# A change to a kernel

A Trainium2 kernel in Tile. Each change is traced through the code before it is run; then its result is given, and at the end why.

## The inputs

From the reference program:

~~~python
kernel_name = 'mk_prb_d1_jaxref_r4_9d34b8'
_drawn_inputs = setup_inputs
def setup_inputs(seed: int=0):
    np.random.seed(seed)
    _w = jnp.asarray
    def _L0_attn_setup():
        import jax, jax.numpy as jnp
        import numpy as np
        B, L, C, H, W = (4, 1024, 256, 16, 128)
        D = C // H
        STRIDE = W // 2
        def _local_attention(x, w_qkv, b_qkv, w_out, b_out):
            b, l, c = x.shape
            pad = -l % W
            x = jnp.pad(x, ((0, 0), (0, pad), (0, 0)))
            lp = l + pad
            qkv = (x @ w_qkv + b_qkv).reshape(b, lp, 3, H, D).transpose(2, 0, 3, 1, 4)
            q, k, v = (qkv[0], qkv[1], qkv[2])
            nw = (lp - W) // STRIDE + 1
            idx = jnp.arange(nw)[:, None] * STRIDE + jnp.arange(W)[None, :]
            qw = q[:, :, idx, :]
            kw = k[:, :, idx, :]
            vw = v[:, :, idx, :]
            scores = jnp.einsum('bhnqd,bhnkd->bhnqk', qw, kw) / jnp.sqrt(jnp.float32(D))
            probs = jax.nn.softmax(scores, axis=-1)
            ow = jnp.einsum('bhnqk,bhnkd->bhnqd', probs, vw)
            o = ow.transpose(0, 2, 3, 1, 4).reshape(b, nw * W, c)
            o = o @ w_out + b_out
            return o[:, :l, :]
        key = jax.random.key(seed)
        k0, k1, k2 = jax.random.split(key, 3)
        s = 0.02
        return {'x': jax.random.normal(k0, (B, L, C), jnp.float32), 'w_qkv': jax.random.normal(k1, (C, 3 * C), jnp.float32) * s, 'b_qkv': jnp.zeros((3 * C,), jnp.float32), 'w_out': jax.random.normal(k2, (C, C), jnp.float32) * s, 'b_out': jnp.zeros((C,), jnp.float32)}
    _L0_attn_in = _L0_attn_setup()
    def _L0_ffn_setup():
        import jax, jax.numpy as jnp
        import numpy as np
        TOP_K = 2
        key = jax.random.key(seed)
        k1, k2, k3, k4 = jax.random.split(key, 4)
        B, T, D, H, E = (2, 512, 256, 512, 8)
        x = jax.random.normal(k1, (B, T, D), dtype=jnp.float32)
        w12 = jax.random.normal(k2, (E, 2 * H, D), dtype=jnp.float32) * D ** (-0.5)
        w3 = jax.random.normal(k3, (E, D, H), dtype=jnp.float32) * H ** (-0.5)
        gate_w = jax.random.normal(k4, (E, D), dtype=jnp.float32) * D ** (-0.5)
        return {'x': x, 'w12': w12, 'w3': w3, 'gate_w': gate_w}
    _L0_ffn_in = _L0_ffn_setup()
    _d = {'L0_attn_x': _L0_attn_in['x'], 'L0_attn_w_qkv': _L0_attn_in['w_qkv'], 'L0_attn_b_qkv': _L0_attn_in['b_qkv'], 'L0_attn_w_out': _L0_attn_in['w_out'], 'L0_attn_b_out': _L0_attn_in['b_out'], 'L0_ffn_w12': _L0_ffn_in['w12'], 'L0_ffn_w3': _L0_ffn_in['w3'], 'L0_ffn_gate_w': _L0_ffn_in['gate_w']}
    _x0 = _d['L0_attn_x']
    _d['L0_attn_x'] = jax.random.normal(jax.random.fold_in(jax.random.key(seed), 1), (8, 512, 256), dtype=_x0.dtype)
    del _x0
    return _d
def setup_inputs(seed=0):
    import zlib
    import numpy as np
    out = dict(_drawn_inputs(seed))
    spreads = {'L0_attn_b_qkv': (0.0, 0.285), 'L0_attn_b_out': (0.0, 0.1)}
    factors = {'L0_attn_w_qkv': 7.014}
    for name, (base, spread) in spreads.items():
        noise = np.random.default_rng([zlib.crc32(name.encode()), seed]).standard_normal(out[name].shape)
        drawn = base * np.exp(spread * noise) if base else spread * noise
        out[name] = jnp.asarray(drawn.astype(out[name].dtype))
    for name, factor in factors.items():
        out[name] = (out[name] * factor).astype(out[name].dtype)
    return out
~~~

## The kernel

This version passes the check below.

~~~python
from contextlib import ExitStack
import concourse.bass as bass
import concourse.tile as tile
from concourse import mybir
from concourse.masks import make_identity
from concourse._compat import with_exitstack
F32 = mybir.dt.float32
I32 = mybir.dt.int32
AF = mybir.ActivationFunctionType
ALU = mybir.AluOpType
AX = mybir.AxisListType
PSUM = bass.MemoryType.PSUM
DRAM = bass.MemoryType.DRAM
PE = mybir.EngineType.PE
P = 128
B, L, C = 8, 512, 256
HEADS, D = 16, 16
W, STRIDE = 128, 64
NWIN = L // W
LQ = (NWIN - 1) * STRIDE + W
E, FF = 8, 512
KC = C // P
FC = FF // P
NT = L // P
HP = 32
NJ = P // HP
NG = HEADS // NJ
VW = 18
EPS = 1e-5
MASKED = -1e38
TT = B * NT
SLOTS = 2 * TT + E - 1
W3AT = KC * 2 * FF
EW = W3AT + FC * C
FIRST = 6
SCAN = 16
@with_exitstack
def tile_attn_moe_block(
    ctx: ExitStack,
    tc: tile.TileContext,
    x: bass.AP,
    w_qk: bass.AP,
    b_qk: bass.AP,
    w_v: bass.AP,
    b_v: bass.AP,
    w_out: bass.AP,
    b_out: bass.AP,
    w12t: bass.AP,
    w3t: bass.AP,
    gate_wt: bass.AP,
    out: bass.AP,
):
    nc = tc.nc
    const = ctx.enter_context(tc.tile_pool(name="const", bufs=1))
    res = ctx.enter_context(tc.tile_pool(name="res", bufs=1))
    small = ctx.enter_context(tc.tile_pool(name="small", bufs=2))
    k4 = ctx.enter_context(tc.tile_pool(name="k4", bufs=2))
    k5 = ctx.enter_context(tc.tile_pool(name="k5", bufs=4))
    k2 = ctx.enter_context(tc.tile_pool(name="k2", bufs=9))
    k1 = ctx.enter_context(tc.tile_pool(name="k1", bufs=12))
    ps_h = ctx.enter_context(tc.tile_pool(name="ps_h", bufs=4, space=PSUM))
    ps_m = ctx.enter_context(tc.tile_pool(name="ps_m", bufs=2, space=PSUM))
    ps_y = ctx.enter_context(tc.tile_pool(name="ps_y", bufs=2, space=PSUM))
    dram = ctx.enter_context(tc.tile_pool(name="dram", bufs=1, space=DRAM))
    xg = dram.tile([SLOTS * P, C], F32, name="xg")
    yg = dram.tile([SLOTS * P, C], F32, name="yg")
    rd = [dram.tile([NT, P, C], F32, tag=f"rd{b}", name=f"rd{b}") for b in range(B)]
    wall = res.tile([P, E * EW], F32, name="wall")
    x_all = wall[:, : TT * C].rearrange("p (t c) -> p t c", c=C)
    xn_all = wall[:, 5 * EW : 5 * EW + TT * C].rearrange("p (t c) -> p t c", c=C)
    xnT = [res.tile([P, KC, LQ], F32, tag=f"xnT{b}", name=f"xnT{b}") for b in range(B)]
    for b in range(B):
        nc.sync.dma_start(
            out=x_all[:, b * NT : (b + 1) * NT, :],
            in_=x[b].rearrange("(t p) c -> p t c", p=P),
        )
    zero = const.tile([P, C], F32, name="zero")
    nc.gpsimd.memset(zero, 0.0)
    nc.sync.dma_start(
        out=xg.rearrange("(i p) c -> p i c", p=P),
        in_=zero.unsqueeze(1).to_broadcast([P, SLOTS, C]),
    )
    gw = const.tile([P, KC, E], F32, name="gw")
    nc.gpsimd.dma_start(out=gw, in_=gate_wt.rearrange("(k p) e -> p k e", p=P))
    wqk = const.tile([P, KC, 2, NG, P], F32, name="wqk")
    nc.gpsimd.dma_start(
        out=wqk, in_=w_qk.rearrange("(k p) s g m -> p k s g m", p=P)
    )
    wv = const.tile([P, KC, HEADS * VW], F32, name="wv")
    nc.gpsimd.dma_start(out=wv, in_=w_v.rearrange("(k p) m -> p k m", p=P))
    wo = const.tile([P, KC, C], F32, name="wo")
    nc.gpsimd.dma_start(out=wo, in_=w_out.rearrange("(k p) c -> p k c", p=P))
    bqk = const.tile([P, 2 * NG], F32, name="bqk")
    nc.gpsimd.dma_start(out=bqk, in_=b_qk)
    bv = const.tile([P, HEADS * VW], F32, name="bv")
    nc.gpsimd.dma_start(out=bv, in_=b_v.partition_broadcast(P))
    bo = const.tile([P, C], F32, name="bo")
    nc.gpsimd.dma_start(out=bo, in_=b_out.partition_broadcast(P))
    ident = const.tile([P, P], F32, name="ident")
    make_identity(nc, ident)
    eps = const.tile([P, 1], F32, name="eps")
    nc.gpsimd.memset(eps, EPS)
    order = const.tile([P, E], F32, name="order")
    for e in range(E):
        nc.gpsimd.memset(order[:, e : e + 1], float(e - E))
    order_b = order.unsqueeze(1).to_broadcast([P, TT, E])
    mpads = []
    for i in range(2):
        mpad = const.tile([P, NG, P], F32, tag=f"mpad{i}", name=f"mpad{i}")
        nc.gpsimd.memset(mpad, 0.0)
        mpads.append(mpad)
    ones = const.tile([P, P], F32, name="ones")
    nc.gpsimd.memset(ones, 1.0)
    earlier = const.tile([P, P], F32, name="earlier")
    nc.gpsimd.affine_select(
        out=earlier,
        in_=ones,
        compare_op=ALU.is_gt,
        fill=0.0,
        base=0,
        pattern=[[1, P]],
        channel_multiplier=-1,
    )
    counti = const.tile([P, SLOTS], I32, name="counti")
    nc.gpsimd.iota(counti, pattern=[[1, SLOTS]], base=0, channel_multiplier=0)
    count = const.tile([P, SLOTS], F32, name="count")
    nc.gpsimd.tensor_copy(count, counti)
    scores = ps_y.tile([P, TT, E], F32, tag="y", name="scores")
    def prologue(b):
        xt = x_all[:, b * NT : (b + 1) * NT, :]
        xn = xn_all[:, b * NT : (b + 1) * NT, :]
        mv = small.tile([P, NT, 2], F32, tag="mv", name="mv")
        for t in range(NT):
            st = small.tile([P, 6], F32, tag="st", name="st")
            nc.vector.bn_stats(st, xt[:, t, :])
            nc.vector.bn_aggr(mv[:, t, :], st)
        rstd = small.tile([P, NT], F32, tag="rstd", name="rstd")
        nc.scalar.activation(rstd, mv[:, :, 1], AF.Sqrt, bias=eps)
        nc.vector.reciprocal(rstd, rstd)
        for t in range(NT):
            nc.vector.tensor_scalar(
                xn[:, t, :],
                xt[:, t, :],
                mv[:, t, 0:1],
                rstd[:, t : t + 1],
                ALU.subtract,
                ALU.mult,
            )
        rest = k4.tile([P, KC, L], F32, tag="k4", name="xnTall")
        for k in range(KC):
            pt = ps_h.tile([P, L], F32, tag="h", name="pt")
            for t in range(NT):
                nc.tensor.transpose(
                    pt[:, t * P : (t + 1) * P], xn[:, t, k * P : (k + 1) * P], ident
                )
            nc.scalar.copy(rest[:, k, :], pt)
        nc.gpsimd.tensor_copy(xnT[b], rest[:, :, :LQ])
        for t in range(NT):
            for k in range(KC):
                nc.tensor.matmul(
                    scores[:, b * NT + t, :],
                    rest[:, k, t * P : (t + 1) * P],
                    gw[:, k, :],
                    start=(k == 0),
                    stop=(k == KC - 1),
                )
    def over_e(t):
        return t.unsqueeze(2).to_broadcast([P, TT, E])
    desk = [
        wall[:, TT * C + i * TT * E : TT * C + (i + 1) * TT * E].rearrange(
            "p (t e) -> p t e", e=E
        )
        for i in range(6)
    ]
    idx = [const.tile([P, TT], I32, tag=f"idx{i}", name=f"idx{i}") for i in range(2)]
    p1 = const.tile([P, TT], F32, name="p1")
    p2 = const.tile([P, TT], F32, name="p2")
    expert = const.tile([P, SLOTS], I32, name="expert")
    def route():
        s, hit, one1, rest, one2, both = desk
        m1 = small.tile([P, TT], F32, tag="m1", name="m1")
        m2 = small.tile([P, TT], F32, tag="m2", name="m2")
        first = small.tile([P, TT], F32, tag="first", name="first")
        def first_best(sc, m, one):
            nc.vector.tensor_reduce(m, sc, AX.X, ALU.max)
            nc.vector.tensor_tensor(hit, sc, over_e(m), ALU.is_ge)
            nc.vector.tensor_tensor(hit, hit, order_b, ALU.mult)
            nc.vector.tensor_reduce(first, hit, AX.X, ALU.min)
            nc.vector.tensor_tensor(one, order_b, over_e(first), ALU.is_equal)
        nc.vector.tensor_copy(s, scores)
        first_best(s, m1, one1)
        nc.vector.scalar_tensor_tensor(rest, one1, MASKED, s, ALU.mult, ALU.add)
        first_best(rest, m2, one2)
        nc.vector.tensor_tensor(both, one1, one2, ALU.add)
        scan = []
        for i in range(2):
            t = const.tile([P, SCAN + TT, E], F32, tag=f"scan{i}", name=f"scan{i}")
            nc.gpsimd.memset(t[:, :SCAN, :], 0.0)
            scan.append(t)
        nc.vector.tensor_copy(scan[0][:, SCAN:, :], both)
        step, a = 1, 0
        while step < TT:
            nc.vector.tensor_tensor(
                scan[1 - a][:, SCAN:, :],
                scan[a][:, SCAN:, :],
                scan[a][:, SCAN - step : SCAN + TT - step, :],
                ALU.add,
            )
            step, a = 2 * step, 1 - a
        pr = ps_m.tile([P, TT + 1, E], F32, tag="m", name="rank")
        nc.tensor.matmul(
            pr.rearrange("p t e -> p (t e)"),
            ones,
            scan[a][:, SCAN - 1 :, :].rearrange("p t e -> p (t e)"),
            start=True,
            stop=False,
            skip_group_check=True,
        )
        nc.tensor.matmul(
            pr[:, :TT, :].rearrange("p t e -> p (t e)"),
            earlier,
            both.rearrange("p t e -> p (t e)"),
            start=False,
            stop=True,
            skip_group_check=True,
        )
        nc.vector.tensor_tensor(p2, m2, m1, ALU.subtract)
        nc.scalar.activation(p2, p2, AF.Exp)
        nc.vector.tensor_scalar(p1, p2, 1.0, None, ALU.add)
        nc.vector.reciprocal(p1, p1)
        nc.vector.tensor_tensor(p2, p2, p1, ALU.mult)
        full = small.tile([P, E, TT], F32, tag="full", name="full", bufs=1)
        nc.vector.scalar_tensor_tensor(
            full,
            count[:, :TT].unsqueeze(1).to_broadcast([P, E, TT]),
            float(P),
            pr[:, TT, :].unsqueeze(2).to_broadcast([P, E, TT]),
            ALU.mult,
            ALU.is_lt,
        )
        tiles = [
            const.tile([P, E + E], F32, tag=f"tiles{i}", name=f"tiles{i}")
            for i in range(2)
        ]
        for t in tiles:
            nc.gpsimd.memset(t[:, :E], 0.0)
        nc.vector.tensor_reduce(tiles[0][:, E:], full, AX.X, ALU.add)
        step, i = 1, 0
        while step < E:
            nc.vector.tensor_tensor(
                tiles[1 - i][:, E:],
                tiles[i][:, E:],
                tiles[i][:, E - step : 2 * E - step],
                ALU.add,
            )
            step, i = 2 * step, 1 - i
        base = tiles[i][:, E - 1 : 2 * E - 1]
        slot = hit
        nc.vector.scalar_tensor_tensor(
            slot,
            base.unsqueeze(1).to_broadcast([P, TT, E]),
            float(P),
            pr[:, :TT, :],
            ALU.mult,
            ALU.add,
        )
        for one, ix in ((one1, idx[0]), (one2, idx[1])):
            nc.vector.tensor_tensor(one, one, slot, ALU.mult)
            nc.vector.tensor_reduce(first, one, AX.X, ALU.add)
            nc.vector.tensor_copy(ix, first)
        ge = small.tile([P, SLOTS, E - 1], F32, tag="ge", name="ge", bufs=1)
        nc.vector.tensor_tensor(
            ge,
            count.unsqueeze(2).to_broadcast([P, SLOTS, E - 1]),
            base[:, 1:].unsqueeze(1).to_broadcast([P, SLOTS, E - 1]),
            ALU.is_ge,
        )
        ef = small.tile([P, SLOTS], F32, tag="ef", name="ef", bufs=1)
        nc.vector.tensor_reduce(ef, ge, AX.X, ALU.add)
        nc.vector.tensor_scalar(expert, ef, float(EW), None, ALU.mult)
    def dispatch():
        for t in range(TT):
            for ix in idx:
                nc.gpsimd.indirect_dma_start(
                    out=xg,
                    out_offset=bass.IndirectOffsetOnAxis(ap=ix[:, t : t + 1], axis=0),
                    in_=xn_all[:, t, :],
                    in_offset=None,
                )
    def load_experts():
        for e in range(E):
            at = e * EW
            nc.sync.dma_start(
                out=wall[:, at : at + W3AT].rearrange("p (k h) -> p k h", k=KC),
                in_=w12t[e].rearrange("(k p) h -> p k h", p=P),
            )
            nc.sync.dma_start(
                out=wall[:, at + W3AT : at + EW].rearrange("p (k c) -> p k c", k=FC),
                in_=w3t[e].rearrange("(k p) c -> p k c", p=P),
            )
    def attention(b):
        xb = k4.tile([P, NT, C], F32, tag="k4", name=f"xb{b}")
        nc.sync.dma_start(out=xb, in_=x[b].rearrange("(t p) c -> p t c", p=P))
        nc.gpsimd.tensor_tensor(
            xb, xb, bo.unsqueeze(1).to_broadcast([P, NT, C]), ALU.add
        )
        qT = k5.tile([P, NG, LQ], F32, tag="k5", name=f"qT{b}")
        kT = k5.tile([P, NG, LQ], F32, tag="k5", name=f"kT{b}")
        for g in range(NG):
            for side, dst in ((0, qT), (1, kT)):
                pq = ps_m.tile([P, 512], F32, tag="m", name="pq")
                for k in range(KC):
                    nc.tensor.matmul(
                        pq[:, :LQ],
                        wqk[:, k, side, g, :],
                        xnT[b][:, k, :],
                        start=(k == 0),
                        stop=(k == KC - 1),
                    )
                bias = bqk[:, side * NG + g : side * NG + g + 1]
                if side == 0:
                    nc.vector.tensor_scalar(
                        dst[:, g, :], pq[:, :LQ], bias, D**-0.5, ALU.add, ALU.mult
                    )
                else:
                    nc.scalar.activation(
                        dst[:, g, :], pq[:, :LQ], AF.Identity, bias=bias
                    )
                yield
        for n in range(NWIN):
            yield from window(b, n, qT, kT, xb)
    def window(b, n, qT, kT, xb):
        w0 = n * STRIDE
        pv = ps_m.tile([P, 512], F32, tag="m", name="pval")
        for k in range(KC):
            nc.tensor.matmul(
                pv[:, : HEADS * VW],
                xnT[b][:, k, w0 : w0 + W],
                wv[:, k, :],
                start=(k == 0),
                stop=(k == KC - 1),
            )
        v = k1.tile([P, HEADS, VW], F32, tag="k1", name="v")
        nc.vector.tensor_tensor(
            v.rearrange("p h d -> p (h d)"), pv[:, : HEADS * VW], bv, ALU.add
        )
        yield
        mpad = mpads[b % 2]
        for j in range(NJ):
            rows = slice(j * HP, (j + 1) * HP)
            sc = ps_h.tile([P, NG, W], F32, tag="h", name="sc")
            for g in range(NG):
                nc.tensor.matmul(
                    sc[:, g, :],
                    qT[rows, g, w0 : w0 + W],
                    kT[rows, g, w0 : w0 + W],
                    start=True,
                    stop=True,
                )
            nc.vector.tensor_reduce(
                mpad[:, :, j * HP + D], sc, AX.X, ALU.max, negate=True
            )
            yield
        pm = ps_m.tile([P, 512], F32, tag="m", name="pm")
        for g in range(NG):
            nc.tensor.transpose(pm[:, g * P : (g + 1) * P], mpad[:, g, :], ident)
        qa = k2.tile([P, NG, W], F32, tag="k2", name="qa")
        nc.vector.tensor_tensor(
            qa, pm.rearrange("p (g q) -> p g q", g=NG), qT[:, :, w0 : w0 + W], ALU.add
        )
        yield
        prs = []
        for j in range(NJ):
            rows = slice(j * HP, (j + 1) * HP)
            st = ps_h.tile([P, NG, W], F32, tag="h", name="scT")
            for g in range(NG):
                nc.tensor.matmul(
                    st[:, g, :],
                    kT[rows, g, w0 : w0 + W],
                    qa[rows, g, :],
                    start=True,
                    stop=True,
                )
            pr = k2.tile([P, NG, W], F32, tag="k2", name="pr")
            nc.scalar.activation(pr, st, AF.Exp)
            prs.append(pr)
            yield
        po = ps_y.tile([P, 512], F32, tag="y", name="po")
        pw = po[:, : HEADS * VW].rearrange("p (h d) -> p h d", h=HEADS)
        for j in range(NJ):
            for g in range(NG):
                h = g * NJ + j
                nc.tensor.matmul(
                    pw[:, h, :], prs[j][:, g, :], v[:, h, :], start=True, stop=True
                )
        rden = small.tile([P, HEADS], F32, tag="rden", name="rden")
        nc.vector.reciprocal(rden, pw[:, :, D])
        o = k1.tile([P, HEADS, D], F32, tag="k1", name="o")
        nc.vector.tensor_tensor(
            o, pw[:, :, :D], rden.unsqueeze(2).to_broadcast([P, HEADS, D]), ALU.mult
        )
        yield
        pt = ps_y.tile([P, 512], F32, tag="y", name="pot")
        of = o.rearrange("p h d -> p (h d)")
        for k in range(KC):
            nc.tensor.transpose(
                pt[:, k * P : (k + 1) * P], of[:, k * P : (k + 1) * P], ident
            )
        oT = k1.tile([P, KC, W], F32, tag="k1", name="oT")
        nc.scalar.copy(oT.rearrange("p k q -> p (k q)"), pt[:, : KC * W])
        yield
        pp = ps_y.tile([P, 512], F32, tag="y", name="pp")
        for k in range(KC):
            nc.tensor.matmul(
                pp[:, :C], oT[:, k, :], wo[:, k, :], start=(k == 0), stop=(k == KC - 1)
            )
        r = k1.tile([P, C], F32, tag="k1", name="r")
        nc.vector.tensor_tensor(r, pp[:, :C], xb[:, n, :], ALU.add)
        nc.sync.dma_start(out=rd[b][n], in_=r)
        yield
    def fetch(i):
        g = k1.tile([P, C], F32, tag="k1", name="xgt")
        nc.sync.dma_start(out=g, in_=xg[i * P : (i + 1) * P, :])
        return g
    def turn(g):
        pt = ps_m.tile([P, 512], F32, tag="m", name="pxg")
        for k in range(KC):
            nc.tensor.transpose(
                pt[:, k * P : (k + 1) * P], g[:, k * P : (k + 1) * P], ident
            )
        gT = k1.tile([P, KC, P], F32, tag="k1", name="xgT")
        nc.scalar.copy(gT.rearrange("p k t -> p (k t)"), pt[:, : KC * P])
        return gT
    def hidden(gT, at):
        ph = []
        for half in range(2):
            p = ps_h.tile([P, FF], F32, tag="h", name=f"h{half + 1}")
            for k in range(KC):
                nc.tensor.matmul(
                    p,
                    gT[:, k, :],
                    wall[:, bass.ds(at + (k * 2 * FF + half * FF), FF)],
                    start=(k == 0),
                    stop=(k == KC - 1),
                )
            ph.append(p)
        s = k2.tile([P, FF], F32, tag="k2", name="silu")
        nc.scalar.activation(s, ph[0], AF.Silu)
        hid = k2.tile([P, FF], F32, tag="k2", name="hid")
        nc.vector.tensor_tensor(hid, ph[1], s, ALU.mult)
        return hid
    def turn_hidden(hid):
        pt = ps_m.tile([P, 512], F32, tag="m", name="phid")
        for f in range(FC):
            nc.tensor.transpose(
                pt[:, f * P : (f + 1) * P], hid[:, f * P : (f + 1) * P], ident
            )
        hT = k2.tile([P, FC, P], F32, tag="k2", name="hidT")
        nc.scalar.copy(hT.rearrange("p f t -> p (f t)"), pt)
        return hT
    def project(i, hT, at):
        py = ps_y.tile([P, 512], F32, tag="y", name="py")
        for f in range(FC):
            nc.tensor.matmul(
                py[:, :C],
                hT[:, f, :],
                wall[:, bass.ds(at + (W3AT + f * C), C)],
                start=(f == 0),
                stop=(f == FC - 1),
            )
        y = k1.tile([P, C], F32, tag="k1", name="y")
        nc.vector.tensor_copy(y, py[:, :C])
        nc.sync.dma_start(out=yg[i * P : (i + 1) * P, :], in_=y)
    def where(i):
        return nc.values_load(
            expert[0:1, i : i + 1],
            engines=(PE,),
            min_val=0,
            max_val=(E - 1) * EW,
            skip_runtime_bounds_check_because="a count of at most E - 1 times EW",
        )
    def experts():
        got = [fetch(0), fetch(1)]
        turned = turn(got[0])
        at = where(0)
        before = None
        for i in range(SLOTS):
            if i + 2 < SLOTS:
                got.append(fetch(i + 2))
            hid = hidden(turned, at)
            if i + 1 < SLOTS:
                turned = turn(got[i + 1])
                after = where(i + 1)
            if before is not None:
                project(*before)
            before = (i, turn_hidden(hid), at)
            at = after
        project(*before)
    def combine(b, t):
        T = b * NT + t
        r = k1.tile([P, C], F32, tag="k1", name="rc")
        nc.sync.dma_start(out=r, in_=rd[b][t])
        for ix, p in zip(idx, (p1, p2)):
            g = k1.tile([P, C], F32, tag="k1", name="yt")
            nc.gpsimd.indirect_dma_start(
                out=g,
                out_offset=None,
                in_=yg,
                in_offset=bass.IndirectOffsetOnAxis(ap=ix[:, T : T + 1], axis=0),
            )
            nc.vector.scalar_tensor_tensor(
                r, g, p[:, T : T + 1], r, ALU.mult, ALU.add
            )
        nc.sync.dma_start(out=out[b, t * P : (t + 1) * P, :], in_=r)
    def together(gens):
        gens = list(gens)
        live = []
        while gens or live:
            while gens and len(live) < 2:
                live.append(gens.pop(0))
            for g in list(live):
                if next(g, live) is live:
                    live.remove(g)
            yield
    for b in range(B):
        prologue(b)
    route()
    dispatch()
    load_experts()
    for _ in together(attention(b) for b in range(FIRST)):
        pass
    experts()
    done = [(b, t) for b in range(FIRST) for t in range(NT)]
    for n, _ in enumerate(together(attention(b) for b in range(FIRST, B))):
        if n % 2 and done:
            combine(*done.pop(0))
    for b, t in done:
        combine(b, t)
    for b in range(FIRST, B):
        for t in range(NT):
            combine(b, t)
def kernel(
    L0_attn_x,
    L0_attn_w_qkv,
    L0_attn_b_qkv,
    L0_attn_w_out,
    L0_attn_b_out,
    L0_ffn_w12,
    L0_ffn_w3,
    L0_ffn_gate_w,
):
    import numpy as np
    import concourse.bacc as bacc
    from concourse.bass_utils import run_bass_kernel_spmd
    w_qkv = np.asarray(L0_attn_w_qkv).reshape(C, 3, HEADS, D)
    b_qkv = np.asarray(L0_attn_b_qkv).reshape(3, HEADS, D)
    f32 = np.float32
    w_qk = np.zeros((C, 2, HEADS, HP), f32)
    w_qk[..., :D] = w_qkv[:, :2]
    b_qk = np.zeros((2, HEADS, HP), f32)
    b_qk[..., :D] = b_qkv[:2]
    b_qk[1, :, D] = 1.0
    w_v = np.zeros((C, HEADS, VW), f32)
    w_v[..., :D] = w_qkv[:, 2]
    b_v = np.zeros((HEADS, VW), f32)
    b_v[..., :D] = b_qkv[2]
    b_v[:, D] = 1.0
    ins = {
        "x": np.asarray(L0_attn_x),
        "w_qk": w_qk.reshape(C, 2, NG, P),
        "b_qk": b_qk.reshape(2 * NG, P).T,
        "w_v": w_v.reshape(C, HEADS * VW),
        "b_v": b_v.reshape(HEADS * VW),
        "w_out": np.asarray(L0_attn_w_out),
        "b_out": np.asarray(L0_attn_b_out),
        "w12t": np.asarray(L0_ffn_w12).transpose(0, 2, 1),
        "w3t": np.asarray(L0_ffn_w3).transpose(0, 2, 1),
        "gate_wt": np.asarray(L0_ffn_gate_w).T,
    }
    nc = bacc.Bacc("TRN2", target_bir_lowering=False, num_devices=1)
    arrays, args = {}, []
    for name, a in ins.items():
        a = np.ascontiguousarray(a)
        arrays[f"in_{name}"] = a
        args.append(
            nc.dram_tensor(
                f"in_{name}", a.shape, mybir.dt.from_np(a.dtype), kind="ExternalInput"
            ).ap()
        )
    args.append(nc.dram_tensor("out_0", (B, L, C), F32, kind="ExternalOutput").ap())
    with tile.TileContext(nc) as tc:
        tile_attn_moe_block(tc, *args)
    r = run_bass_kernel_spmd(nc, [arrays], core_ids=[0])
    return r.results[0]["out_0"]
~~~

## The check

Each version is built for the chip and then run in the instruction-level simulator with its race detector on. The run must end, and the outputs must be finite and agree with the reference within bounds. A version can fail by a data race, a semaphore race, a deadlock, NaN or inf, wrong values, a read of memory that it has not written, or a refusal by the build. The simulator fills memory that was never written with NaN and refuses most reads of bytes that still belong to an earlier tile. Tile gives a tile its slot at its first write; tiles of one tag take their slots in the order in which the code first writes them, while other ready work may be reordered; a deadlock over slots is found when the kernel is built.

## Change 1, to the kernel above

~~~diff
--- before.py
+++ after.py
@@ -522,13 +522,16 @@
                 if next(g, live) is live:
                     live.remove(g)
             yield
-    for b in range(B):
-        prologue(b)
-    route()
-    dispatch()
-    load_experts()
-    for _ in together(attention(b) for b in range(FIRST)):
-        pass
+    prologue(0)
+    prologue(1)
+    ahead = list(range(2, B))
+    for n, _ in enumerate(together(attention(b) for b in range(FIRST))):
+        if ahead and n % 3 == 2:
+            prologue(ahead.pop(0))
+            if not ahead:
+                route()
+                dispatch()
+                load_experts()
     experts()
     done = [(b, t) for b in range(FIRST) for t in range(NT)]
     for n, _ in enumerate(together(attention(b) for b in range(FIRST, B))):
~~~

### Trace

**Step 1. The diff, in order.**
- The loop `for b in range(B): prologue(b)` becomes `prologue(0)` and `prologue(1)`. It touches `x_all`, `xn_all`, `xnT[b]`, `scores` (tag "y", PSUM), `pt` (tag "h", PSUM), `xnTall` (tag "k4") and the `small` tags.
- `ahead = [2..7]`, and `prologue(ahead.pop(0))` is called when `n % 3 == 2` inside the loop over `together(attention(b) for b in range(FIRST))`. The two bodies share tags "k4" and "h".
- `route()`, `dispatch()` and `load_experts()` move into that loop, after the last prologue. They touch "rank" (tag "m"), `desk`, `idx`, `xg` and `wall`.
- `experts()` and what follows it stay as they were.

**Step 2. When do the moved calls run?**
NG = 16/4 = 4, so attention yields 8 times in its projection loop. Each window then yields once for `v`, 4 times for `sc`, once for `qa`, 4 times for `pr`, and once each for `o`, `oT` and `r`. That is 13 per window, and NWIN = 4, so 52 + 8 = 60 yields per attention. `together` runs one step of each of two live generators per trip.

Prologues 2, 3, 4, 5, 6, 7 are called after trips n = 2, 5, 8, 11, 14, 17. Route, dispatch and the expert loads follow at n = 17. Attention(2) starts near n = 60, so `xnT[2]` is written in code long before `xnT[b][:, k, :]` reads it. Attention 0 and 1 read only `xnT[0]` and `xnT[1]`, which the first two calls write. The data order by name holds.

**Step 3. Does `scores` collide with the attention tiles of tag "y"?**
`scores` is first written in prologue(0) and last read by `nc.vector.tensor_copy(s, scores)` in `route()`. It holds one of the 2 slots of `ps_y`. In attention(0) the steps are 0 to 7 projection, 8 `v`, 9 to 12 `sc`, 13 `qa`, 14 to 17 `pr`, and 18 `po`. `po` is written at n = 18, after route at n = 17 in code. Even before that, one slot would remain and each of `po`, `pot` and `pp` is freed within its own step. Tag "y" makes no cycle by itself.

**Step 4. Tag "m", 2 slots.**
`pq`, `pval` and `pm` are each written and read within one step. "rank" is written in `route()` and last read by the `slot` instruction there. None of them stays live over a yield, so nothing is held here by this tag alone.

**Step 5. Tag "k4", 2 slots: who holds them?**
First writes in code order are:
- `xnTall` of prologue(0), then `xnTall` of prologue(1). Each is released after `nc.gpsimd.tensor_copy(xnT[b], rest[:, :, :LQ])` and its `scores` matmuls.
- `xb0`, by the DMA in attention(0)'s first step at n = 0.
- `xb1`, by attention(1)'s first step at n = 0.
- `xnTall` of prologue(2), after n = 2.

`xb` is read by `nc.vector.tensor_tensor(r, pp[:, :C], xb[:, n, :], ALU.add)` in every window. The last read is with n = 3, in step 59 of its attention. So from n = 0 both slots belong to `xb0` and `xb1`, and the earliest release is the end of attention(0). The `xnTall` of prologue(2) can get a slot only then.

In the kernel before the change all eight `xnTall` came ahead of `xb0`, so this wait was not there.

**Step 6. Is that only a delay, or does attention(0) wait for the prologue?**
Attention(0) reads nothing that prologue(2) produces, and other ready work may be reordered past the stalled copy. The question is which shared slots the stalled prologue keeps.

In the prologue, `pt = ps_h.tile(..., tag="h")` is first written by `nc.tensor.transpose(pt[...], xn[...], ident)`. It is read by `nc.scalar.copy(rest[:, k, :], pt)`. That copy for k = 0 is the first write of `rest`, so it needs the "k4" slot. Until it runs, `pt` is not released, and `pt` for k = 1 is likewise held by its copy into the same tile.

Tag "h" has 4 slots. Projection steps use no "h" tile. In order:
- prologue(0) and prologue(1): four `pt` tiles, all released, because their `rest` tiles have slots.
- prologue(2), after n = 2: `pt` k = 0 and k = 1, two slots held.
- prologue(3), after n = 5: `pt` k = 0 and k = 1, two more held. Its `rest` stands behind that of prologue(2) in "k4".
- prologue(4), after n = 8: its first `pt` is the fifth pending "h" tile and finds no free slot.
- attention(0), step 9 at n = 9: `sc = ps_h.tile(..., tag="h")`, first written after all of those.

The inputs of the transposes do not block them: `xn_all` comes from vector work on `x_all`, whose loads are issued at the top, and the `small` tiles "mv", "st" and "rstd" are freed by that same work. So the four slots do fill.

**Step 7. Could a reordering let `sc` go first?**
Tiles of one tag are first written in the order of the code. `sc` of window 0 stands behind the `pt` tiles of prologues 2, 3 and 4. Even if the scheduler held a transpose back, `sc` could not overtake it. Prologue(4)'s first `pt` needs one of the four earlier ones released, and every one of those waits for a "k4" tile.

**Step 8. The cycle closed.**
- `xnTall` of prologue(2) needs `xb0` or `xb1` released.
- `xb0` needs the `r` of window 3, which needs `po`, `prs`, `qa` and `mpad`, and so the `sc` tiles of window 0 onward. `xb1` needs the same of attention(1).
- Those `sc` tiles need "h" slots, behind prologue(4)'s `pt`.
- That `pt` needs a `nc.scalar.copy(rest...)` of prologue(2) or (3), which needs the "k4" slot.

No edge in this ring depends on timing, so every schedule meets it. It is a cycle over slots, which is found when the kernel is built.

**Step 9. The remaining places, briefly.**
`load_experts()` overwrites `x_all`, `desk` and `xn_all` inside `wall`. It still stands after the last prologue, `route()` and `dispatch()` in code, and Tile tracks write-after-read on the tile `wall`. Attention reads `x[b]` again from DRAM, so it does not need `x_all`. `mpads` is untouched by the prologue. `n` of the loop does not clash with the generator's own `n`. No new operand, shape or dtype appears and no pool grows, so there is no new refusal on space or operand rules.

**Step 10. Weighing.**
Data order, tag "y", tag "m" and the `wall` overlays hold. The held `xb0`/`xb1` pair in "k4", coupled with the four-slot "h" tag, blocks progress on every schedule, ahead of any value being computed. The forecast is a deadlock over slots, reported at the build.

Verdict before the run: it deadlocks (chance of passing: 3 in 100).

### Result

The version deadlocked.

~~~text
DeadlockException: Deadlock detected!
Tile pt_438 (needed by I-439, InstMatmult from kernel.py::153) is waiting for a slot of tag 'h' of pool 'ps_h' (bufs=4); all of that tag's slots are held by pt_304, pt_310, pt_370, pt_376.
Tile xnTall_303 (needed by I-309, InstTensorCopy from kernel.py::156) is waiting for a slot of tag 'k4' of pool 'k4' (bufs=2); all of that tag's slots are held by xb0_249, xb1_258.
If the tiles on a line above must be live at the same time, raise bufs= for their tag or give some of them another tag.
  line 594, in kernel: with tile.TileContext(nc) as tc:
~~~

## Trying a fix

Steps 5 to 8 found it. `xnTall_303` waits in "k4" on `xb0_249` and `xb1_258`. `pt_438` waits in "h" on `pt_304`, `pt_310`, `pt_370` and `pt_376`, the stalled `pt` pairs of prologues 2 and 3. No "k4" slot may stay held throughout an attention.

~~~diff
--- before.py
+++ after.py
@@ -300,9 +300,4 @@
             )
     def attention(b):
-        xb = k4.tile([P, NT, C], F32, tag="k4", name=f"xb{b}")
-        nc.sync.dma_start(out=xb, in_=x[b].rearrange("(t p) c -> p t c", p=P))
-        nc.gpsimd.tensor_tensor(
-            xb, xb, bo.unsqueeze(1).to_broadcast([P, NT, C]), ALU.add
-        )
         qT = k5.tile([P, NG, LQ], F32, tag="k5", name=f"qT{b}")
         kT = k5.tile([P, NG, LQ], F32, tag="k5", name=f"kT{b}")
@@ -329,6 +324,6 @@
                 yield
         for n in range(NWIN):
-            yield from window(b, n, qT, kT, xb)
-    def window(b, n, qT, kT, xb):
+            yield from window(b, n, qT, kT)
+    def window(b, n, qT, kT):
         w0 = n * STRIDE
         pv = ps_m.tile([P, 512], F32, tag="m", name="pval")
@@ -416,5 +411,7 @@
             )
         r = k1.tile([P, C], F32, tag="k1", name="r")
-        nc.vector.tensor_tensor(r, pp[:, :C], xb[:, n, :], ALU.add)
+        nc.sync.dma_start(out=r, in_=x[b, n * P : (n + 1) * P, :])
+        nc.gpsimd.tensor_tensor(r, r, bo, ALU.add)
+        nc.vector.tensor_tensor(r, pp[:, :C], r, ALU.add)
         nc.sync.dma_start(out=rd[b][n], in_=r)
         yield
~~~

Each window loads its 128 rows of `x` into its existing `r` tile and adds `bo` and `pp` there. "k4" then serves only `xnTall`, freed inside each prologue, so the copies release every `pt`. No pool grows, and `r` still occupies one "k1" slot within one step. The remaining risk is a hidden fault in the moved `route()` or `load_experts()`, or in the larger number of small loads. The row mapping and sum order are unchanged. Chance of passing: 88 in 100.

The patched version passed the check.

The run confirms that the build finds no ring over slots and that the outputs agree; the patched version was not run on a chip. The patch cures the fault and keeps the interleaving. It gives up the single early load of `xb` and its one bias add per attention. "No "k4" slot may stay held" is too broad: one free slot for `xnTall` beside the held ones would break this ring.

## Why change 1 failed

The deciding rule is the check's own: tiles of one tag are first written in the order of the code, so no reordering lets `sc` pass a waiting `pt`. Before the change all eight `xnTall` preceded both `xb` in "k4", and that order protected the same lines.

On a chip. The build stops while the instructions are being ordered, so no program exists and nothing reaches a chip.

The trace in hindsight. Steps 5 and 6 decided it, and the message names the holders they give. Step 7 rested on the stated order of first writes, and step 8 closed the ring.

The stopped build left steps 3 and 4, on tags "y" and "m", and the `wall` overlays of step 9 unsettled. The patched version keeps those lines and passes, which agrees with those steps. The trace named no second fault, and none showed.

To carry over. When a block is moved among code that shares its pool tags, count the slots still held at the new place, and check whether their last reader needs, directly or through other work, a tile of any tag that stands behind the moved block's waiting tiles.
